# A change to a kernel

A Trainium2 kernel in Tile for eight cores. Each change is traced through the code before it is run; then its result is given, and at the end why.

## The inputs

From the reference program:

~~~python
kernel_name = 'mk_adaln_d1_jaxref_r8_92bda3'
~~~

The reference program's inputs, by name, type and shape, before any split over the cores:

~~~text
L0_attn_x: bfloat16 [4, 1024, 128]
L0_attn_Wq: bfloat16 [128, 128]
L0_attn_Wk: bfloat16 [128, 128]
L0_attn_Wv: bfloat16 [128, 128]
L0_attn_Wo: bfloat16 [128, 128]
L0_ffn_rw1: bfloat16 [128, 128]
L0_ffn_rb1: bfloat16 [128]
L0_ffn_rw2: bfloat16 [128, 8]
L0_ffn_rb2: bfloat16 [8]
L0_ffn_we1: bfloat16 [8, 128, 512]
L0_ffn_be1: bfloat16 [8, 512]
L0_ffn_we2: bfloat16 [8, 512, 128]
L0_ffn_be2: bfloat16 [8, 128]
L0_c: bfloat16 [4, 128]
L0_wmod: bfloat16 [128, 768]
~~~

## The kernel

This version passes the check below. Lines that stand in the diff are not repeated here, as marked.

~~~python
# ... lines 1 to 4 stand in the diff
F32 = mybir.dt.float32
F32R = mybir.dt.float32r
BF = mybir.dt.bfloat16
AF = mybir.ActivationFunctionType
# ... lines 9 to 14 stand in the diff
NH = 16
# ... lines 16 to 21 stand in the diff
def _rope_table():
    pos = np.arange(1024, dtype=np.float32)
# ... lines 24 to 65 stand in the diff
        nc.sync.dma_start(out=rw1b[:], in_=ins["L0_ffn_rw1"][:, :])
        rw2b = cst.tile([128, 8], BF, name="rw2b")
        nc.sync.dma_start(out=rw2b[:], in_=ins["L0_ffn_rw2"][:, :])
        rb2b = cst.tile([1, 8], BF, name="rb2b")
        nc.sync.dma_start(out=rb2b[:], in_=ins["L0_ffn_rb2"][:].rearrange("(o d) -> o d", o=1))
        be2b = cst.tile([1, NE, 128], BF, name="be2b")
# ... lines 72 to 345 stand in the diff
~~~

## The check

Each version is built for the chip and then run in the instruction-level simulator with its race detector on. The run must end, and the outputs must be finite and agree with the reference within bounds. A version can fail by a data race, a semaphore race, a deadlock, NaN or inf, wrong values, a read of memory that it has not written, or a refusal by the build. The simulator fills memory that was never written with NaN and refuses most reads of bytes that still belong to an earlier tile. Tile gives a tile its slot at its first write; tiles of one tag take their slots in the order in which the code first writes them, while other ready work may be reordered; a deadlock over slots is found when the kernel is built.

## Change 1, to the kernel above

~~~diff
--- before.py
+++ after.py
@@ -1,4 +1,6 @@
 import math
+from collections import deque
+from contextlib import ExitStack
 import numpy as np
 import concourse.bass as bass
 from concourse import mybir
@@ -9,6 +11,7 @@
 OP = mybir.AluOpType
 AX = mybir.AxisListType
 PSUM = bass.MemoryType.PSUM
+ET = mybir.EngineType
 D = 128
 NT = 8
 NQ = 4
@@ -16,6 +19,8 @@
 HD = 8
 NE = 8
 EPS = 1e-5
+ORDER = (0, 2, 1, 3)
+LEAD = 5
 def input_shard_spec():
     b = ("core_a", "core_b")
     return {"L0_attn_x": (b, None, None), "L0_c": (b, None)}
@@ -24,42 +29,55 @@
     fr = np.exp(np.arange(0, HD, 2, dtype=np.float32) * np.float32(-math.log(10000.0) / HD)).astype(np.float32)
     ang = (pos[:, None] * fr[None, :]).astype(np.float32)
     return np.concatenate([np.cos(ang), -np.sin(ang)], axis=1).astype(np.float32)
+def _const_table():
+    t = np.zeros((128, 132), np.float32)
+    t[:, 0:128] = np.eye(128)
+    r = np.arange(128) // 32
+    t[:, 128] = (r % 2 == 0)
+    t[:, 129] = (r % 2 == 1)
+    t[:, 130] = EPS
+    t[:, 131] = -0.5
+    return t
 def kernel(tc, ins, outs):
     nc = tc.nc
     out = outs[0]
     x, c = ins["L0_attn_x"], ins["L0_c"]
     table = nc.inline_tensor(_rope_table(), name="rope_table")
-    ident_d = nc.inline_tensor(np.eye(128, dtype=np.float32), name="ident_table")
+    const_d = nc.inline_tensor(_const_table(), name="const_table")
     pid = nc.sync.partition_id()
     half = pid % 2
     own0 = half * 512
     oth0 = (1 - half) * 512
-    from contextlib import ExitStack
     with ExitStack() as es:
         cst = es.enter_context(tc.sbuf_pool(name="cst", bufs=1))
         wrk = es.enter_context(tc.sbuf_pool(name="wrk", bufs=2))
-        pex = es.enter_context(tc.tile_pool(name="pex", bufs=2, space=PSUM))
-        pmx = es.enter_context(tc.tile_pool(name="pmx", bufs=1, space=PSUM))
+        pex = es.enter_context(tc.tile_pool(name="pex", bufs=3, space=PSUM))
+        pmx = es.enter_context(tc.tile_pool(name="pmx", bufs=2, space=PSUM))
         pms = es.enter_context(tc.tile_pool(name="pms", bufs=1, space=PSUM))
-        def ex2():
-            return pex.tile([128, 2, 512], F32, tag="ex", name="ex")
+        es.enter_context(tc.manual_schedule(engines={ET.PE, ET.DVE, ET.Activation, ET.Pool}))
+        def ex1(shape=(128, 512), dt=F32):
+            return pex.tile(list(shape), dt, tag="ex", name="ex")
+        def mx2():
+            return pmx.tile([128, 2, 512], F32, tag="mx", name="mx")
+        def ms1(shape, dt=F32):
+            return pms.tile(list(shape), dt, tag="ms", name="ms")
         xt = cst.tile([128, NT, 128], BF, name="xt")
         nc.sync.dma_start(out=xt[:, 0:4, :], in_=x[0, bass.ds(own0, 512), :].rearrange("(t p) d -> p t d", p=128))
         nc.sync.dma_start(out=xt[:, 4:8, :], in_=x[0, bass.ds(oth0, 512), :].rearrange("(t p) d -> p t d", p=128))
-        idf = cst.tile([128, 128], F32, name="idf")
-        nc.scalar.dma_start(out=idf[:], in_=ident_d[:, :])
+        pack = cst.tile([34, 128], BF, name="pack")
+        nc.scalar.dma_start(out=pack[33:34, :], in_=c[:, :])
+        nc.scalar.dma_start(out=pack[0:32, :], in_=ins["L0_ffn_be1"][:, :].rearrange("e (b h) -> (e b) h", h=128))
+        nc.scalar.dma_start(out=pack[32:33, :], in_=ins["L0_ffn_rb1"][:].rearrange("(o d) -> o d", o=1))
+        cf = cst.tile([128, 132], F32, name="cf")
+        nc.gpsimd.dma_start(out=cf[:], in_=const_d[:, :])
+        wmod = cst.tile([128, 768], BF, name="wmod")
+        nc.gpsimd.dma_start(out=wmod[:], in_=ins["L0_wmod"][:, :])
         wqkv = cst.tile([128, 3, 128], BF, name="wqkv")
         for i, n in enumerate(("L0_attn_Wq", "L0_attn_Wk", "L0_attn_Wv")):
             nc.scalar.dma_start(out=wqkv[:, i, :], in_=ins[n][:, :])
-        pack = cst.tile([34, 128], BF, name="pack")
-        nc.gpsimd.dma_start(out=pack[33:34, :], in_=c[:, :])
-        wmod = cst.tile([128, 768], BF, name="wmod")
-        nc.gpsimd.dma_start(out=wmod[:], in_=ins["L0_wmod"][:, :])
         tab = cst.tile([128, NT, 8], F32, name="tab")
         nc.sync.dma_start(out=tab[:, 0:4, :], in_=table[bass.ds(own0, 512), :].rearrange("(t p) d -> p t d", p=128))
         nc.sync.dma_start(out=tab[:, 4:8, :], in_=table[bass.ds(oth0, 512), :].rearrange("(t p) d -> p t d", p=128))
-        nc.sync.dma_start(out=pack[0:32, :], in_=ins["L0_ffn_be1"][:, :].rearrange("e (b h) -> (e b) h", h=128))
-        nc.sync.dma_start(out=pack[32:33, :], in_=ins["L0_ffn_rb1"].unsqueeze(0) if False else ins["L0_ffn_rb1"][:].rearrange("(o d) -> o d", o=1))
         wo = cst.tile([128, 128], BF, name="wo")
         nc.sync.dma_start(out=wo[:], in_=ins["L0_attn_Wo"][:, :])
         rw1b = cst.tile([128, 128], BF, name="rw1b")
@@ -72,274 +90,401 @@
         nc.sync.dma_start(out=be2b[:], in_=ins["L0_ffn_be2"][:, :].rearrange("(o e) d -> o e d", o=1))
         we1 = cst.tile([128, NE, 512], BF, name="we1")
         we2 = cst.tile([128, NE, 4, 128], BF, name="we2")
+        for e in range(NE):
+            nc.sync.dma_start(out=we2[:, e], in_=ins["L0_ffn_we2"][e].rearrange("(b p) d -> p b d", p=128))
         for e0 in (0, 4):
             nc.sync.dma_start(out=we1[:, e0:e0 + 4, :], in_=ins["L0_ffn_we1"][e0:e0 + 4].rearrange("e d h -> d e h"))
-        for e in range(NE):
-            nc.sync.dma_start(out=we2[:, e], in_=ins["L0_ffn_we2"][e].rearrange("(b p) d -> p b d", p=128))
-        idb = cst.tile([128, 128], BF, name="idb")
-        nc.vector.tensor_copy(idb[:], idf[:])
-        KN = cst.tile([128, NT, NH, 32], BF, name="KN")
-        QN = cst.tile([128, NQ, NH, 32], BF, name="QN")
-        nc.gpsimd.memset(KN[:], 0.0)
-        nc.gpsimd.memset(QN[:], 0.0)
-        nc.gpsimd.memset(KN[:, :, :, 24:25], -1.0)
+        idf, maskE, maskO, epsc, nhalf = cf[:, 0:128], cf[:, 128:129], cf[:, 129:130], cf[:, 130:131], cf[:, 131:132]
         V = cst.tile([128, NT, NH, 9], BF, name="V")
-        nc.gpsimd.memset(V[:, :, :, 8:9], 1.0)
+        KN = cst.tile([128, 4, NT, 4, 32], BF, name="KN")
+        QN = cst.tile([128, 4, NQ, 4, 32], BF, name="QN")
+        warm = cst.tile([128, 1], F32, name="warm")
+        nc.vector.memset(warm[:], 0.0)
+        nc.scalar.activation(warm[:], warm[:], AF.Exp)
+        for g in range(4):
+            nc.vector.memset(KN[:, g, :, :, 24:25], -1.0)
+            nc.vector.memset(KN[:, g, :, :, 25:32], 0.0)
+            nc.vector.memset(QN[:, g, :, :, 24:32], 0.0)
+        nc.vector.memset(V[:, :, :, 8:9], 1.0)
         ones = cst.tile([128, 128], F32, name="ones")
         nc.gpsimd.memset(ones[:], 1.0)
         onesb = cst.tile([1, 128], BF, name="onesb")
         nc.gpsimd.memset(onesb[:], 1.0)
-        nhalf = cst.tile([128, 1], F32, name="nhalf")
-        nc.gpsimd.memset(nhalf[:], -0.5)
-        epsc = cst.tile([128, 1], F32, name="epsc")
-        nc.gpsimd.memset(epsc[:], EPS)
-        pkp = pms.tile([128, 34], BF, tag="ms", name="pkp")
+        idb = cst.tile([128, 128], BF, name="idb")
+        nc.scalar.copy(idb[:], idf)
+        pk = cst.tile([128, 34], F32, name="pk")
+        pkp = ms1([128, 34], BF)
         nc.tensor.transpose(pkp[:], pack[:], idb[0:34, 0:34])
-        pk = cst.tile([128, 34], F32, name="pk")
         nc.vector.tensor_copy(pk[:], pkp[:])
         ccol = pk[:, 33:34]
         sc = cst.tile([128, 2], F32, name="sc")
         nc.scalar.activation(sc[:, 0:1], ccol, AF.Tanh, scale=0.5)
+        W = cst.tile([128, 256], F32R, name="W")
+        wps = ex1([128, 3, 128], BF)
+        for i in range(3):
+            nc.tensor.transpose(wps[:, i, :], wqkv[:, i, :], idb[:])
+        st = cst.tile([128, NT, 6], F32, name="st")
+        mv = cst.tile([128, NT, 2], F32, name="mv")
+        rs = cst.tile([128, NT], F32, name="rs")
+        rt = cst.tile([128, NT], F32, name="rt")
+        def stats(t4):
+            s4 = slice(4 * t4, 4 * t4 + 4)
+            for t in range(4 * t4, 4 * t4 + 4):
+                nc.vector.bn_stats(st[:, t, :], xt[:, t, :])
+            for t in range(4 * t4, 4 * t4 + 4):
+                nc.vector.bn_aggr(mv[:, t, :], st[:, t, :])
+            nc.gpsimd.tensor_scalar(rt[:, s4], mv[:, s4, 1], EPS, None, OP.add)
+            nc.gpsimd.tensor_tensor(rs[:, s4], rt[:, s4], nhalf.to_broadcast([128, 4]), OP.pow)
+        stats(0)
         nc.vector.tensor_scalar(sc[:, 0:1], sc[:, 0:1], 1.0, 0.5, OP.add, OP.mult)
         nc.vector.tensor_tensor(sc[:, 1:2], sc[:, 0:1], ccol, OP.mult)
-        wmf = cst.tile([128, 768], F32, name="wmf")
-        nc.gpsimd.tensor_copy(wmf[:], wmod[:])
-        mps = pms.tile([128, 8], F32, tag="ms", name="mps")
+        sch = cst.tile([128, 2], BF, name="sch")
+        nc.vector.tensor_copy(sch[:, 0:1], sc[:, 1:2])
+        nc.vector.tensor_tensor(sch[:, 1:2], sc[:, 1:2], sch[:, 0:1], OP.subtract)
+        mps = ms1([128, 6])
         for m in range(6):
-            nc.tensor.matmul(mps[:, m:m + 1], lhsT=wmf[:, m * 128:(m + 1) * 128], rhs=sc[:, 1:2], start=True, stop=True)
+            for k in range(2):
+                nc.tensor.matmul(mps[:, m:m + 1], lhsT=wmod[:, m * 128:(m + 1) * 128], rhs=sch[:, k:k + 1], start=(k == 0), stop=(k == 1))
         mod = cst.tile([128, 6], F32, name="mod")
-        nc.vector.tensor_copy(mod[:], mps[:, 0:6])
+        nc.vector.tensor_copy(mod[:], mps[:])
         nc.vector.tensor_scalar(mod[:, 1:2], mod[:, 1:2], 1.0, None, OP.add)
         nc.vector.tensor_scalar(mod[:, 4:5], mod[:, 4:5], 1.0, None, OP.add)
-        gm = cst.tile([128, 4], F32, name="gm")
-        for i, m in ((0, 2), (1, 5)):
-            nc.vector.tensor_scalar(gm[:, 2 + i:3 + i], mod[:, m:m + 1], 0.0, 2.0, OP.is_ge, OP.mult)
-            nc.vector.scalar_tensor_tensor(gm[:, i:i + 1], mod[:, m:m + 1], -1.0, mod[:, m:m + 1], OP.mult, OP.max)
-            nc.vector.tensor_scalar(gm[:, i:i + 1], gm[:, i:i + 1], 0.25, None, OP.max)
-            nc.vector.scalar_tensor_tensor(gm[:, i:i + 1], gm[:, 2 + i:3 + i], -1.0, gm[:, i:i + 1], OP.add, OP.mult)
         sa, ca1, sb, cb1 = mod[:, 0:1], mod[:, 1:2], mod[:, 3:4], mod[:, 4:5]
-        ga, gb = gm[:, 0:1], gm[:, 1:2]
-        W = cst.tile([128, 256], F32R, name="W")
-        wps = pmx.tile([128, 3, 128], BF, tag="mx1", name="wps")
-        for i in range(3):
-            nc.tensor.transpose(wps[:, i, :], wqkv[:, i, :], idb[:])
         nc.scalar.mul(W[:, 0:64], wps[:, 0, 0::2], 1.0 / math.sqrt(HD))
         nc.scalar.copy(W[:, 64:128], wps[:, 1, 0::2])
         nc.scalar.copy(W[:, 128:256], wps[:, 2, :])
-        wos = cst.tile([128, 128], BF, name="wos")
-        nc.vector.tensor_scalar(wos[:], wo[:], ga, None, OP.mult)
-        wop = pms.tile([128, 128], BF, tag="ms", name="wop")
-        nc.tensor.transpose(wop[:], wos[:], idb[:])
-        woT = cst.tile([128, 128], BF, name="woT")
-        nc.vector.tensor_copy(woT[:], wop[:])
-        st = cst.tile([128, NT, 6], F32, name="st")
-        mv = cst.tile([128, NT, 2], F32, name="mv")
-        for t in range(NT):
-            nc.vector.bn_stats(st[:, t, :], xt[:, t, :])
-            nc.vector.bn_aggr(mv[:, t, :], st[:, t, :])
-        rs = cst.tile([128, NT], F32, name="rs")
-        nc.scalar.activation(rs[:], mv[:, :, 1], AF.Sqrt, bias=epsc[:])
-        nc.vector.reciprocal(rs[:], rs[:])
         hT = cst.tile([128, NT, 128], F32R, name="hT")
-        for t4 in range(2):
-            tp = pmx.tile([128, 512], F32, tag="mx1", name="tp")
+        def make_h(t4):
+            tp = ex1()
             for t in range(4 * t4, 4 * t4 + 4):
-                xh = wrk.tile([128, 128], F32, tag="xh", name="xh", bufs=4)
+                xh = wrk.tile([128, 128], F32, tag="xh", name="xh", bufs=8)
                 nc.vector.tensor_scalar(xh[:], xt[:, t, :], mv[:, t, 0:1], rs[:, t:t + 1], OP.subtract, OP.mult)
-                nc.tensor.transpose(tp[:, (t % 4) * 128:(t % 4 + 1) * 128], xh[:], idf[:])
+                nc.tensor.transpose(tp[:, (t % 4) * 128:(t % 4 + 1) * 128], xh[:], idf)
             nc.scalar.activation(hT[:, 4 * t4:4 * t4 + 4, :].rearrange("p a b -> p (a b)"), tp[:], AF.Identity, bias=sa, scale=ca1)
-        KT = cst.tile([128, 4, 1024], BF, name="KT")
-        QT = cst.tile([128, 4, 512], BF, name="QT")
         kr = cst.tile([128, NT, NH, 8], F32, name="kr")
         qr = cst.tile([128, NQ, NH, 8], F32, name="qr")
-        for t4 in range(2):
-            pr = ex2()
+        def qkv(t4):
+            pr = mx2()
             prv = pr[:].rearrange("p a (t c) -> p (a t) c", t=2)
             for i in range(4):
                 nc.tensor.matmul(prv[:, i, :], lhsT=hT[:, 4 * t4 + i, :], rhs=W[:], start=True, stop=True)
-            ts = slice(4 * t4, 4 * t4 + 4)
-            def rope(dst, c0):
-                for s in range(4):
-                    tt = 4 * t4 + s
-                    cosb = tab[:, tt, 0:4].unsqueeze(1).to_broadcast([128, NH, 4])
-                    sinb = tab[:, tt, 4:8].unsqueeze(1).to_broadcast([128, NH, 4])
-                    src = prv[:, s, c0:c0 + 64].rearrange("p (h i) -> p h i", i=4)
-                    nc.vector.tensor_tensor(dst[:, tt, :, 0:4], src, cosb, OP.mult)
-                    nc.vector.tensor_tensor(dst[:, tt, :, 4:8], src, sinb, OP.mult)
-            rope(kr, 64)
-            if t4 == 0:
-                rope(qr, 0)
-            for i in range(4):
-                nc.scalar.copy(V[:, 4 * t4 + i, :, 0:8], prv[:, i, 128:256].rearrange("p (h i) -> p h i", i=8))
-        for g in range(4):
+            return prv
+        def rope(prv, dst, c0, t4):
+            s4 = slice(4 * t4, 4 * t4 + 4)
+            src = prv[:, :, c0:c0 + 64].rearrange("p t (h i) -> p t h i", i=4)
+            for i, o in ((0, 0), (4, 4)):
+                cs = tab[:, s4, i:i + 4].unsqueeze(2).to_broadcast([128, 4, NH, 4])
+                nc.vector.tensor_tensor(dst[:, s4, :, o:o + 4], src, cs, OP.mult)
+        def vcopy(prv, t4):
+            nc.scalar.copy(V[:, 4 * t4:4 * t4 + 4, :, 0:8], prv[:, :, 128:256].rearrange("p t (h i) -> p t h i", i=8))
+        make_h(0)
+        stats(1)
+        p0 = qkv(0)
+        make_h(1)
+        rope(p0, kr, 64, 0)
+        rope(p0, qr, 0, 0)
+        p1 = qkv(1)
+        rope(p1, kr, 64, 1)
+        KT = cst.tile([128, 4, 1024], BF, name="KT")
+        QE = cst.tile([128, 4, 512], BF, name="QE")
+        QO = cst.tile([128, 4, 512], BF, name="QO")
+        def split_a(g):
             hs = slice(4 * g, 4 * g + 4)
-            nc.vector.tensor_copy(KN[:, :, hs, 0:8], kr[:, :, hs, :])
-            nc.vector.tensor_tensor(KN[:, :, hs, 8:16], kr[:, :, hs, :], KN[:, :, hs, 0:8], OP.subtract)
-            nc.gpsimd.tensor_copy(KN[:, :, hs, 16:24], KN[:, :, hs, 0:8])
-            nc.vector.tensor_copy(QN[:, :, hs, 0:8], qr[:, :, hs, :])
-            nc.vector.tensor_tensor(QN[:, :, hs, 16:24], qr[:, :, hs, :], QN[:, :, hs, 0:8], OP.subtract)
-            nc.gpsimd.tensor_copy(QN[:, :, hs, 8:16], QN[:, :, hs, 0:8])
-            kp = pmx.tile([128, NT, 128], BF, tag="mx1", name="kp")
+            nc.scalar.copy(QN[:, g, :, :, 0:8], qr[:, :, hs, :])
+            nc.scalar.copy(KN[:, g, :, :, 0:8], kr[:, :, hs, :])
+            nc.gpsimd.tensor_copy(QN[:, g, :, :, 8:16], qr[:, :, hs, :])
+            nc.gpsimd.tensor_copy(KN[:, g, :, :, 16:24], kr[:, :, hs, :])
+        def split_b(g, eng):
+            hs = slice(4 * g, 4 * g + 4)
+            eng.tensor_tensor(QN[:, g, :, :, 16:24], qr[:, :, hs, :], QN[:, g, :, :, 0:8], OP.subtract)
+            eng.tensor_tensor(KN[:, g, :, :, 8:16], kr[:, :, hs, :], KN[:, g, :, :, 0:8], OP.subtract)
+        def trans_q(g, pool=ms1):
+            qp = pool([128, NQ, 128], BF)
+            for t in range(NQ):
+                nc.tensor.transpose(qp[:, t, :], QN[:, g, t].rearrange("p h r -> p (h r)"), idb[:])
+            nc.scalar.mul(QE[:, g, :], qp[:].rearrange("p t k -> p (t k)"), maskE)
+            nc.scalar.mul(QO[:, g, :], qp[:].rearrange("p t k -> p (t k)"), maskO)
+        def trans_k(g, pool=ms1):
+            kp = pool([128, NT, 128], BF)
             for t in range(NT):
-                nc.tensor.transpose(kp[:, t, :], KN[:, t, hs, :].rearrange("p h r -> p (h r)"), idb[:])
+                nc.tensor.transpose(kp[:, t, :], KN[:, g, t].rearrange("p h r -> p (h r)"), idb[:])
             nc.scalar.copy(KT[:, g, :], kp[:].rearrange("p t k -> p (t k)"))
-            qp = pmx.tile([128, NQ, 128], BF, tag="mx1", name="qp")
-            for t in range(NQ):
-                nc.tensor.transpose(qp[:, t, :], QN[:, t, hs, :].rearrange("p h r -> p (h r)"), idb[:])
-            nc.scalar.copy(QT[:, g, :], qp[:].rearrange("p t k -> p (t k)"))
-        Mall = cst.tile([128, 16, 8], F32, name="Mall")
-        Mf = Mall[:].rearrange("p u i -> p (u i)")
-        ctx = cst.tile([128, NQ, NH, 8], BF, name="ctx")
-        blocks = [(u, hf, j) for u in range(16) for hf in range(2) for j in range(4)]
-        done = 0
-        def s_block(dst, u, hf, j):
-            qt, g = divmod(u, 4)
-            r = slice(32 * j, 32 * j + 24)
-            nc.tensor.matmul(dst, lhsT=QT[r, g, qt * 128:(qt + 1) * 128], rhs=KT[r, g, hf * 512:(hf + 1) * 512], start=True, stop=True)
-        pos = 0
-        nxt = 2
-        for u in range(16):
-            qt, g = divmod(u, 4)
-            while pos < (u + 1) * 8:
-                n = min(nxt, 128 - pos)
-                if nxt == 2:
-                    mx = pmx.tile([128, 2, 512], F32, tag="mx2", name="mx")
-                    for i in range(n):
-                        s_block(mx[:, i, :], *blocks[pos + i])
-                    nc.vector.tensor_reduce(Mf[:, pos:pos + n], mx[:, 0:n, :], AX.X, OP.max)
-                else:
-                    mx = pmx.tile([128, 512], F32, tag="mx1", name="mx")
-                    s_block(mx[:], *blocks[pos])
-                    nc.vector.tensor_reduce(Mf[:, pos:pos + 1], mx[:], AX.X, OP.max)
-                pos += n
-                nxt = 3 - nxt
-            mrow = wrk.tile([128, 4], BF, tag="mrow", name="mrow", bufs=4)
-            nc.vector.tensor_tensor(mrow[:], Mall[:, u, 0:4], Mall[:, u, 4:8], OP.max)
-            for j in range(4):
-                nc.sync.dma_start(out=QT[32 * j + 24:32 * j + 25, g, qt * 128:(qt + 1) * 128], in_=mrow[:, j:j + 1])
-            ct = pms.tile([128, 4, 9], F32, tag="ms", name="ct")
-            for jp in range(2):
-                for hf in range(2):
-                    ex = ex2()
-                    exv = ex[:].rearrange("p a (t q) -> p a t q", q=128)
-                    for kt in range(4):
-                        for a in range(2):
-                            j = 2 * jp + a
-                            r = slice(32 * j, 32 * j + 25)
-                            k0 = (4 * hf + kt) * 128
-                            nc.tensor.matmul(exv[:, a, kt, :], lhsT=KT[r, g, k0:k0 + 128], rhs=QT[r, g, qt * 128:(qt + 1) * 128], start=True, stop=True)
-                    P = wrk.tile([128, 2, 4, 128], BF, tag="P", name="P", bufs=6)
-                    nc.scalar.activation(P[:].rearrange("p a t q -> p (a t q)"), ex[:].rearrange("p a t -> p (a t)"), AF.Exp)
-                    for a in range(2):
-                        j = 2 * jp + a
-                        for kt in range(4):
-                            first = (jp, hf, a, kt) == (0, 0, 0, 0)
-                            nc.tensor.matmul(ct[:, j, :], lhsT=P[:, a, kt, :], rhs=V[:, 4 * hf + kt, 4 * g + j, :], start=first, stop=(hf == 1 and kt == 3), skip_group_check=True)
-            rl = wrk.tile([128, 4], F32, tag="rl", name="rl")
-            nc.vector.reciprocal(rl[:], ct[:, :, 8])
-            nc.vector.tensor_tensor(ctx[:, qt, 4 * g:4 * g + 4, :], ct[:, :, 0:8], rl[:].unsqueeze(2).to_broadcast([128, 4, 8]), OP.mult)
+        split_a(0)
+        split_b(0, nc.vector)
+        trans_q(0, ex1)
+        trans_k(0, ex1)
+        vcopy(p0, 0)
+        vcopy(p1, 1)
+        gm = cst.tile([128, 6], F32, name="gm")
+        ga, gb = gm[:, 0:1], gm[:, 1:2]
+        gbcb, gbsb = gm[:, 4:5], gm[:, 5:6]
+        woT = cst.tile([128, 128], BF, name="woT")
+        wos = cst.tile([128, 128], BF, name="wos")
+        rb1h = cst.tile([128, 1], F32, name="rb1h")
+        rw1 = cst.tile([128, 128], F32, name="rw1")
+        rw2 = cst.tile([128, 8], F32, name="rw2")
+        rb2 = cst.tile([1, 8], F32, name="rb2")
+        dg = cst.tile([128, 3, 128], F32, name="dg")
+        GB = cst.tile([128, 3, 128], F32, name="GB")
+        w2s = cst.tile([128, NE, 4, 128], BF, name="w2s")
+        be2s = cst.tile([1, NE, 128], BF, name="be2s")
         be1T = pk[:, 0:32]
         rb1 = pk[:, 32:33]
-        rb1h = cst.tile([128, 1], F32, name="rb1h")
-        nc.vector.tensor_scalar(rb1h[:], rb1, 0.5, None, OP.mult)
-        rw1 = cst.tile([128, 128], F32, name="rw1")
-        nc.gpsimd.tensor_copy(rw1[:], rw1b[:])
-        rw2 = cst.tile([128, 8], F32, name="rw2")
-        nc.gpsimd.tensor_scalar(rw2[:], rw2b[:], 0.5, None, OP.mult)
-        rb2 = cst.tile([1, 8], F32, name="rb2")
-        nc.gpsimd.tensor_copy(rb2[:], rb2b[:])
-        dgf = cst.tile([128, 128], F32, name="dgf")
-        nc.vector.tensor_scalar(dgf[:], idf[:], gb, None, OP.mult)
-        dgp = pms.tile([128, 128], F32, tag="ms", name="dgp")
-        nc.tensor.matmul(dgp[:], lhsT=ones[:], rhs=dgf[:], start=True, stop=True)
-        gbB = cst.tile([128, 128], F32, name="gbB")
-        nc.vector.tensor_copy(gbB[:], dgp[:])
-        w2s = cst.tile([128, NE, 4, 128], BF, name="w2s")
-        be2s = cst.tile([1, NE, 128], BF, name="be2s")
-        for e in range(NE):
-            nc.gpsimd.tensor_tensor(w2s[:, e], we2[:, e], gbB[:].unsqueeze(1).to_broadcast([128, 4, 128]), OP.mult)
-        nc.gpsimd.tensor_tensor(be2s[:], be2b[:], gbB[0:1, :].unsqueeze(1).to_broadcast([1, NE, 128]), OP.mult)
+        def gates():
+            for i, m in ((0, 2), (1, 5)):
+                nc.vector.tensor_scalar(gm[:, 2 + i:3 + i], mod[:, m:m + 1], 0.0, 2.0, OP.is_ge, OP.mult)
+                nc.vector.scalar_tensor_tensor(gm[:, i:i + 1], mod[:, m:m + 1], -1.0, mod[:, m:m + 1], OP.mult, OP.max)
+                nc.vector.tensor_scalar(gm[:, i:i + 1], gm[:, i:i + 1], 0.25, None, OP.max)
+                nc.vector.scalar_tensor_tensor(gm[:, i:i + 1], gm[:, 2 + i:3 + i], -1.0, gm[:, i:i + 1], OP.add, OP.mult)
+            nc.gpsimd.tensor_tensor(gbcb, gb, cb1, OP.mult)
+            nc.gpsimd.tensor_tensor(gbsb, gb, sb, OP.mult)
+            nc.gpsimd.tensor_scalar(rb1h[:], rb1, 0.5, None, OP.mult)
+            nc.gpsimd.tensor_scalar(wos[:], wo[:], ga, None, OP.mult)
+            for i, s in enumerate((gb, gbcb, gbsb)):
+                nc.gpsimd.tensor_scalar(dg[:, i, :], idf, s, None, OP.mult)
+            nc.gpsimd.tensor_copy(rw1[:], rw1b[:])
+            nc.gpsimd.tensor_scalar(rw2[:], rw2b[:], 0.5, None, OP.mult)
+            nc.gpsimd.tensor_copy(rb2[:], rb2b[:])
+        def wo_t():
+            wop = ms1([128, 128], BF)
+            nc.tensor.transpose(wop[:], wos[:], idb[:])
+            nc.scalar.copy(woT[:], wop[:])
+        def gb_rows():
+            gp = ms1([128, 384])
+            nc.tensor.matmul(gp[:], lhsT=ones[:], rhs=dg[:].rearrange("p a b -> p (a b)"), start=True, stop=True)
+            nc.scalar.copy(GB[:].rearrange("p a b -> p (a b)"), gp[:])
+        def w2_scale(e):
+            nc.gpsimd.tensor_tensor(w2s[:, e], we2[:, e], GB[:, 0, :].unsqueeze(1).to_broadcast([128, 4, 128]), OP.mult)
+            if e == NE - 1:
+                nc.gpsimd.tensor_tensor(be2s[:], be2b[:], GB[0:1, 0, :].unsqueeze(1).to_broadcast([1, NE, 128]), OP.mult)
+        ctx = cst.tile([128, NQ, NH, 8], BF, name="ctx")
         x1 = cst.tile([128, NQ, 128], F32, name="x1")
         h2T = cst.tile([128, 512], F32, name="h2T")
         h2b = cst.tile([128, 512], BF, name="h2b")
         wts = cst.tile([128, NQ, 8], F32, name="wts")
-        for qt in range(NQ):
-            q0 = qt * 128
-            cp = pms.tile([128, 128], BF, tag="ms", name="cp")
-            nc.tensor.transpose(cp[:], ctx[:, qt].rearrange("p h i -> p (h i)"), idb[:])
-            cT = wrk.tile([128, 128], BF, tag="cT", name="cT")
-            nc.vector.tensor_copy(cT[:], cp[:])
-            ap_ = pms.tile([128, 128], F32, tag="ms", name="ap_")
-            nc.tensor.matmul(ap_[:], lhsT=cT[:], rhs=woT[:], start=True, stop=True)
-            nc.vector.tensor_tensor(x1[:, qt, :], ap_[:], xt[:, qt, :], OP.add)
-            st2 = wrk.tile([128, 8], F32, tag="st2", name="st2")
-            nc.vector.bn_stats(st2[:, 0:6], x1[:, qt, :])
-            nc.vector.bn_aggr(st2[:, 6:8], st2[:, 0:6])
-            r2 = wrk.tile([128, 2], F32, tag="r2", name="r2")
-            nc.gpsimd.tensor_scalar(r2[:, 0:1], st2[:, 7:8], EPS, None, OP.add)
-            nc.gpsimd.tensor_tensor(r2[:, 1:2], r2[:, 0:1], nhalf[:], OP.pow)
-            xh2 = wrk.tile([128, 128], F32, tag="xh2", name="xh2")
-            nc.vector.tensor_scalar(xh2[:], x1[:, qt, :], st2[:, 6:7], r2[:, 1:2], OP.subtract, OP.mult)
-            hp = pms.tile([128, 128], F32, tag="ms", name="hp")
-            nc.tensor.transpose(hp[:], xh2[:], idf[:])
-            nc.scalar.activation(h2T[:, q0:q0 + 128], hp[:], AF.Identity, bias=sb, scale=cb1)
-            nc.gpsimd.tensor_copy(h2b[:, q0:q0 + 128], h2T[:, q0:q0 + 128])
-            zp = pms.tile([128, 128], F32, tag="ms", name="zp")
-            nc.tensor.matmul(zp[:], lhsT=rw1[:], rhs=h2T[:, q0:q0 + 128], start=True, stop=True)
-            th = wrk.tile([128, 128], F32, tag="th", name="th")
-            nc.scalar.activation(th[:], zp[:], AF.Tanh, bias=rb1h[:], scale=0.5)
-            zb = wrk.tile([128, 128], F32, tag="zb", name="zb")
-            nc.vector.tensor_scalar(zb[:], zp[:], rb1, None, OP.add)
-            sz = wrk.tile([128, 128], F32, tag="sz", name="sz")
-            nc.vector.scalar_tensor_tensor(sz[:], th[:], 1.0, zb[:], OP.add, OP.mult)
-            lp = pms.tile([128, 8], F32, tag="ms", name="lp")
-            nc.tensor.matmul(lp[:], lhsT=sz[:], rhs=rw2[:], start=True, stop=False)
-            nc.tensor.matmul(lp[:], lhsT=ones[0:1, :], rhs=rb2[:], start=False, stop=True)
-            lg = wrk.tile([128, 8], F32, tag="lg", name="lg")
-            nc.vector.tensor_copy(lg[:], lp[:])
-            tm = wrk.tile([128, 8], F32, tag="tm", name="tm")
-            nc.vector.max(tm[:], lg[:])
-            sh = wrk.tile([128, 8], F32, tag="sh", name="sh")
-            nc.vector.tensor_scalar(sh[:], lg[:], tm[:, 0:1], None, OP.subtract)
-            ew = wrk.tile([128, 8], F32, tag="ew", name="ew")
-            nc.scalar.activation(ew[:], sh[:], AF.Exp)
-            em = wrk.tile([128, 8], F32, tag="em", name="em")
-            sm = wrk.tile([128, 1], F32, tag="sm", name="sm")
-            nc.vector.scalar_tensor_tensor(em[:], lg[:], tm[:, 1:2], ew[:], OP.is_ge, OP.mult, accum_out=sm[:])
-            rsm = wrk.tile([128, 1], F32, tag="rsm", name="rsm")
-            nc.vector.reciprocal(rsm[:], sm[:])
-            nc.vector.tensor_scalar(wts[:, qt, :], em[:], rsm[:], None, OP.mult)
         acc = cst.tile([128, NQ, 128], F32, name="acc")
         fin = cst.tile([128, NQ, 128], BF, name="fin")
-        for qt in range(NQ):
-            bp = pms.tile([128, 128], F32, tag="ms", name="bp")
-            nc.tensor.matmul(bp[:], lhsT=h2T[:, qt * 128:(qt + 1) * 128], rhs=dgf[:], start=True, stop=True)
-            nc.vector.tensor_tensor(acc[:, qt, :], bp[:], x1[:, qt, :], OP.add)
-        hS = cst.tile([128, NE, 4, 512], BF, name="hS")
-        for e4 in range(2):
-            for e in range(4 * e4, 4 * e4 + 4):
-                for bp2 in range(2):
-                    ex = ex2()
-                    for i in range(2):
-                        b = 2 * bp2 + i
-                        nc.tensor.matmul(ex[:, i, :], lhsT=we1[:, e, b * 128:(b + 1) * 128], rhs=h2b[:], start=True, stop=True)
-                        nc.scalar.activation(hS[:, e, b, :], ex[:, i, :], AF.Silu, bias=be1T[:, 4 * e + b:4 * e + b + 1])
-            for qt in range(NQ):
-                dn = pmx.tile([128, 4, 128], F32, tag="mx1", name="dn")
-                nc.tensor.matmul(dn[:].rearrange("p e d -> p (e d)"), lhsT=onesb[:], rhs=be2s[:, 4 * e4:4 * e4 + 4, :].rearrange("p e d -> p (e d)"), start=True, stop=False, skip_group_check=True)
-                for ei in range(4):
+        def post(qt):
+            q0 = qt * 128
+            d = {}
+            def s1():
+                cp = ms1([128, 128], BF)
+                nc.tensor.transpose(cp[:], ctx[:, qt].rearrange("p h i -> p (h i)"), idb[:])
+                d["cT"] = wrk.tile([128, 128], BF, tag="cT", name="cT")
+                nc.scalar.copy(d["cT"][:], cp[:])
+            def s2():
+                ap_ = ms1([128, 128])
+                nc.tensor.matmul(ap_[:], lhsT=idb[:], rhs=xt[:, qt, :], start=True, stop=False)
+                nc.tensor.matmul(ap_[:], lhsT=d["cT"][:], rhs=woT[:], start=False, stop=True)
+                nc.scalar.copy(x1[:, qt, :], ap_[:])
+                st2 = wrk.tile([128, 8], F32, tag="st2", name="st2")
+                nc.vector.bn_stats(st2[:, 0:6], ap_[:])
+                nc.vector.bn_aggr(st2[:, 6:8], st2[:, 0:6])
+                r2 = wrk.tile([128, 2], F32, tag="r2", name="r2")
+                nc.gpsimd.tensor_scalar(r2[:, 0:1], st2[:, 7:8], EPS, None, OP.add)
+                nc.gpsimd.tensor_tensor(r2[:, 1:2], r2[:, 0:1], nhalf, OP.pow)
+                d["st2"], d["r2"] = st2, r2
+            def s3():
+                xh2 = wrk.tile([128, 128], F32, tag="xh2", name="xh2")
+                nc.vector.tensor_scalar(xh2[:], x1[:, qt, :], d["st2"][:, 6:7], d["r2"][:, 1:2], OP.subtract, OP.mult)
+                hp = ms1([128, 128])
+                nc.tensor.transpose(hp[:], xh2[:], idf)
+                nc.scalar.activation(h2T[:, q0:q0 + 128], hp[:], AF.Identity, bias=sb, scale=cb1)
+                nc.gpsimd.tensor_copy(h2b[:, q0:q0 + 128], h2T[:, q0:q0 + 128])
+                t1 = wrk.tile([128, 128], F32, tag="t1", name="t1")
+                nc.gpsimd.tensor_tensor(t1[:], xh2[:], GB[:, 1, :], OP.mult)
+                nc.gpsimd.tensor_tensor(acc[:, qt, :], x1[:, qt, :], GB[:, 2, :], OP.add)
+                nc.gpsimd.tensor_tensor(acc[:, qt, :], acc[:, qt, :], t1[:], OP.add)
+            def s4():
+                zp = ms1([128, 128])
+                nc.tensor.matmul(zp[:], lhsT=rw1[:], rhs=h2T[:, q0:q0 + 128], start=True, stop=True)
+                th = wrk.tile([128, 128], F32, tag="th", name="th")
+                nc.scalar.activation(th[:], zp[:], AF.Tanh, bias=rb1h[:], scale=0.5)
+                zb = wrk.tile([128, 128], F32, tag="zb", name="zb")
+                nc.scalar.activation(zb[:], zp[:], AF.Identity, bias=rb1)
+                d["th"], d["zb"] = th, zb
+            def s5():
+                sz = wrk.tile([128, 128], F32, tag="sz", name="sz")
+                nc.vector.scalar_tensor_tensor(sz[:], d["th"][:], 1.0, d["zb"][:], OP.add, OP.mult)
+                lp = ms1([128, 8])
+                nc.tensor.matmul(lp[:], lhsT=sz[:], rhs=rw2[:], start=True, stop=False)
+                nc.tensor.matmul(lp[:], lhsT=ones[0:1, :], rhs=rb2[:], start=False, stop=True)
+                lg = wrk.tile([128, 8], F32, tag="lg", name="lg")
+                nc.scalar.copy(lg[:], lp[:])
+                d["lg"] = lg
+            def s6():
+                lg = d["lg"]
+                tm = wrk.tile([128, 8], F32, tag="tm", name="tm")
+                nc.vector.max(tm[:], lg[:])
+                sh = wrk.tile([128, 8], F32, tag="sh", name="sh")
+                nc.vector.tensor_scalar(sh[:], lg[:], tm[:, 0:1], None, OP.subtract)
+                ew = wrk.tile([128, 8], F32, tag="ew", name="ew")
+                nc.scalar.activation(ew[:], sh[:], AF.Exp)
+                d["tm"], d["ew"] = tm, ew
+            def s7():
+                em = wrk.tile([128, 8], F32, tag="em", name="em")
+                sm = wrk.tile([128, 1], F32, tag="sm", name="sm")
+                nc.vector.scalar_tensor_tensor(em[:], d["lg"][:], d["tm"][:, 1:2], d["ew"][:], OP.is_ge, OP.mult, accum_out=sm[:])
+                rsm = wrk.tile([128, 1], F32, tag="rsm", name="rsm")
+                nc.vector.reciprocal(rsm[:], sm[:])
+                nc.vector.tensor_scalar(wts[:, qt, :], em[:], rsm[:], None, OP.mult)
+            return [s1, s2, s3, s4, s5, s6, s7]
+        def down(hS, hsl, qt, e4, parts=1):
+            d = {}
+            def mm(e_lo, e_hi):
+                if e_lo == 0:
+                    d["dn"] = ex1([128, 4, 128])
+                    dn = d["dn"]
+                    nc.tensor.matmul(dn[:].rearrange("p e d -> p (e d)"), lhsT=onesb[:], rhs=be2s[:, 4 * e4:4 * e4 + 4, :].rearrange("p e d -> p (e d)"), start=True, stop=False, skip_group_check=True)
+                dn = d["dn"]
+                for ei in range(e_lo, e_hi):
                     for b in range(4):
-                        nc.tensor.matmul(dn[:, ei, :], lhsT=hS[:, 4 * e4 + ei, b, qt * 128:(qt + 1) * 128], rhs=w2s[:, 4 * e4 + ei, b, :], start=False, stop=(b == 3), skip_group_check=True)
+                        nc.tensor.matmul(dn[:, ei, :], lhsT=hS[:, 4 * e4 + ei, b, hsl], rhs=w2s[:, 4 * e4 + ei, b, :], start=False, stop=(b == 3), skip_group_check=True)
+            def comb():
+                dn = d["dn"]
                 for ei in range(4):
                     e = 4 * e4 + ei
                     dst = fin if e == NE - 1 else acc
                     nc.vector.scalar_tensor_tensor(dst[:, qt, :], dn[:, ei, :], wts[:, qt, e:e + 1], acc[:, qt, :], OP.mult, OP.add)
-        every = cst.tile([128, 8, NQ * 128], BF, name="every")
-        with tc.collective(replica_groups=[list(range(8))], shared_outs=[every[:]], sems=1) as cc:
-            (recv,) = cc.sems
-            cc.remote_dma_broadcast_einops(every[:], fin[:].rearrange("p t d -> p (t d)"), remote_sem=recv, repeat="R p f -> S p R f")
-            cc.wait_inc(recv, 16, acquire=[every[:]])
-        ov = out[:, :, :].rearrange("b (t p) d -> p (b t) d", p=128)
-        ev = every[:].rearrange("p r (t d) -> p (r t) d", d=128)
-        nc.sync.dma_start(out=ov[:, 0:16, :], in_=ev[:, 0:16, :])
-        nc.scalar.dma_start(out=ov[:, 16:32, :], in_=ev[:, 16:32, :])
+            r = [lambda a=a: mm(a, a + 4 // parts) for a in range(0, 4, 4 // parts)]
+            r.append(comb)
+            return r
+        every = cst.tile([128, NQ, 8, 128], BF, name="every")
+        ov = out[:, :, :].rearrange("b (r t p) d -> p t (b r) d", p=128, t=4)
+        def gather(q0, n, eng):
+            for qt in range(q0, q0 + n):
+                with tc.collective(replica_groups=[list(range(8))], shared_outs=[every[:, qt]], sems=1) as cc:
+                    (recv,) = cc.sems
+                    cc.remote_dma_broadcast_einops(every[:, qt], fin[:, qt, :], remote_sem=recv, repeat="R p f -> S p R f")
+                    cc.wait_inc(recv, 16, acquire=[every[:, qt]])
+                eng.dma_start(out=ov[:, qt], in_=every[:, qt])
+        heads = [(u, j) for u in range(16) for j in ORDER]
+        mrow = cst.tile([128, 64], BF, name="mrow")
+        sst = {"blk": 0, "mx": None}
+        def s_step():
+            i = sst["blk"]
+            if i >= 128:
+                return
+            sst["blk"] += 1
+            h, hf = divmod(i, 2)
+            u, j = heads[h]
+            qt, g = divmod(u, 4)
+            if hf == 0:
+                sst["mx"] = mx2()
+            mx = sst["mx"]
+            r = slice(64 * (j // 2), 64 * (j // 2) + 64)
+            Q = QE if j % 2 == 0 else QO
+            nc.tensor.matmul(mx[:, hf, :], lhsT=Q[r, g, qt * 128:(qt + 1) * 128], rhs=KT[r, g, hf * 512:(hf + 1) * 512], start=True, stop=True)
+            if hf == 1:
+                nc.vector.tensor_reduce(mrow[:, h:h + 1], mx[:].rearrange("p a k -> p (a k)"), AX.X, OP.max)
+                row = 32 * j + 24
+                nc.sync.dma_start(out=Q[row:row + 1, g, qt * 128:(qt + 1) * 128], in_=mrow[:, h:h + 1])
+        Ps = {}
+        cts = {}
+        def t_step(i):
+            h, hf = divmod(i, 2)
+            u, j = heads[h]
+            qt, g = divmod(u, 4)
+            r = slice(64 * (j // 2), 64 * (j // 2) + 64)
+            Q = QE if j % 2 == 0 else QO
+            ex = ex1([128, 4, 128])
+            for kt in range(4):
+                k0 = (4 * hf + kt) * 128
+                nc.tensor.matmul(ex[:, kt, :], lhsT=KT[r, g, k0:k0 + 128], rhs=Q[r, g, qt * 128:(qt + 1) * 128], start=True, stop=True)
+            P = wrk.tile([128, 4, 128], BF, tag="P", name="P", bufs=16)
+            nc.scalar.activation(P[:].rearrange("p t q -> p (t q)"), ex[:].rearrange("p t q -> p (t q)"), AF.Exp)
+            Ps[i] = P
+        def pv(i0):
+            u = i0 // 8
+            qt, g = divmod(u, 4)
+            if i0 % 8 == 0:
+                cts[u] = ms1([128, 4, 9])
+            ct = cts[u]
+            for i in range(i0, i0 + 4):
+                h, hf = divmod(i, 2)
+                j = heads[h][1]
+                P = Ps.pop(i)
+                for kt in range(4):
+                    nc.tensor.matmul(ct[:, j, :], lhsT=P[:, kt, :], rhs=V[:, 4 * hf + kt, 4 * g + j, :], start=(i % 8 == 0 and kt == 0), stop=(hf == 1 and kt == 3), skip_group_check=True)
+            if i0 % 8 == 4:
+                rl = wrk.tile([128, 4], F32, tag="rl", name="rl")
+                nc.vector.reciprocal(rl[:], ct[:, :, 8])
+                nc.vector.tensor_tensor(ctx[:, qt, 4 * g:4 * g + 4, :], ct[:, :, 0:8], rl[:].unsqueeze(2).to_broadcast([128, 4, 8]), OP.mult)
+        lead = {1: lambda: split_a(1), 2: lambda: split_b(1, nc.gpsimd), 3: lambda: trans_q(1), 4: lambda: trans_k(1),
+                5: lambda: split_a(2), 6: lambda: split_b(2, nc.gpsimd), 7: lambda: gates(), 8: lambda: trans_q(2), 9: lambda: trans_k(2)}
+        for k in range(2 * LEAD):
+            s_step()
+            if k in lead:
+                lead[k]()
+        bg = deque()
+        fg = deque([lambda: split_a(3), lambda: split_b(3, nc.gpsimd), lambda: trans_q(3), lambda: trans_k(3), wo_t, gb_rows]
+                   + [lambda e=e: w2_scale(e) for e in range(NE)])
+        def moe2():
+            hS = cst.tile([128, NE, 4, 256], BF, name="hS")
+            q = deque()
+            for e in range(NE):
+                for b2 in range(2):
+                    s_step()
+                    ex = ex1([128, 2, 256])
+                    for i in range(2):
+                        b = 2 * b2 + i
+                        nc.tensor.matmul(ex[:, i, :], lhsT=we1[:, e, b * 128:(b + 1) * 128], rhs=h2b[:, 0:256], start=True, stop=True)
+                        nc.scalar.activation(hS[:, e, b, :], ex[:, i, :], AF.Silu, bias=be1T[:, 4 * e + b:4 * e + b + 1])
+                    if q and b2 == 1:
+                        q.popleft()()
+                if e % 4 == 3:
+                    for qt in range(2):
+                        q.extend(down(hS, slice(qt * 128, qt * 128 + 128), qt, e // 4))
+            while q:
+                q.popleft()()
+        NS = 128
+        pvd = 6
+        next_pv = 0
+        for i in range(NS):
+            if i == 64 + 16:
+                moe2()
+                gather(0, 2, nc.sync)
+            s_step()
+            t_step(i)
+            if i - pvd >= next_pv + 3:
+                pv(next_pv)
+                next_pv += 4
+                if next_pv % 8 == 0 and next_pv % 32 == 0:
+                    bg.extend(post(next_pv // 32 - 1))
+            elif next_pv % 8 == 0:
+                if fg and i < 40:
+                    fg.popleft()()
+                elif bg:
+                    bg.popleft()()
+        while next_pv < NS:
+            pv(next_pv)
+            next_pv += 4
+        tail = post(3)
+        def moe1(qt, stages):
+            hS = cst.tile([128, NE, 4, 128], BF, name="hS%d" % qt)
+            q0 = qt * 128
+            for e2 in range(4):
+                up = mx2()
+                for i in range(2):
+                    e = 2 * e2 + i
+                    nc.tensor.matmul(up[:, i, :], lhsT=pack[0:32, :], rhs=idb[0:32, 4 * e:4 * e + 4].unsqueeze(2).to_broadcast([32, 4, 128]), start=True, stop=False, skip_group_check=True)
+                    for b in range(4):
+                        nc.tensor.matmul(up[:, i, b * 128:(b + 1) * 128], lhsT=we1[:, e, b * 128:(b + 1) * 128], rhs=h2b[:, q0:q0 + 128], start=False, stop=(b == 3), skip_group_check=True)
+                nc.scalar.activation(hS[:, 2 * e2:2 * e2 + 2].rearrange("p e b t -> p (e b t)"), up[:].rearrange("p a t -> p (a t)"), AF.Silu)
+                if stages:
+                    stages.popleft()()
+                    if stages:
+                        stages.popleft()()
+            for e4 in range(2):
+                for s in down(hS, slice(0, 128), qt, e4):
+                    s()
+            while stages:
+                stages.popleft()()
+        for s in tail[0:5]:
+            s()
+        tail[5]()
+        tail[6]()
+        moe1(2, deque())
+        gather(2, 1, nc.sync)
+        moe1(3, deque())
+        gather(3, 1, nc.sync)
~~~

### Trace

**1. Hunks in order.**
- Imports: `deque`, `ExitStack`; constants `ET`, `ORDER`, `LEAD`.
- `_const_table`: identity, two masks, EPS and -0.5 in one DRAM table, loaded as `cf`.
- Pools: `pex` 3, `pmx` 2, `pms` 1, with tags `ex`, `mx`, `ms`. `manual_schedule` is entered for PE, DVE, Activation and Pool.
- Loads are reordered; `pack` moves to the scalar queue.
- `KN`/`QN` are grouped by g. `QT` becomes the masked `QE`/`QO`.
- Stats, modulation, QKV, rope and splits become functions.
- Gates, `GB` and scaled weights become background jobs `fg`; the per-tile epilogue becomes seven stages in `bg`.
- Attention becomes `s_step`/`t_step`/`pv`. The MoE becomes `moe2` (tiles 0, 1) and `moe1` (tiles 2, 3). The gather is done per `qt`.

**2. PSUM space.** `ex` is 512 fp32 = 2048 bytes, one bank, times 3. `mx` is 2 x 512 fp32, two banks, times 2 = 4. `ms` is one bank; its largest tiles are `kp` with 8 x 128 bf16 = 2048 bytes and `gp` with 384 fp32 = 1536. The sum is 8 banks, exactly what the Trainium skill's PSUM page gives per partition. It fits.

**3. Constants.** `idf`, `maskE`, `maskO`, `nhalf` are columns 0:128, 128, 129, 131 of `cf`, all written by one DMA over [128, 132]. `pack` rows 0:32, 32 and 33 are written by three DMAs before the 34-row transpose. No byte of either is left out.

**4. Are all 32 rows of each head written before the transposes?** For QN, 0:8 and 8:16 come from `split_a`, 16:24 from `split_b`, 24:32 from memset. For KN, 0:8 and 16:24 come from `split_a`, 8:16 from `split_b`, 24 is -1 and 25:32 is 0. Every column has a writer.

**5. Masked scores.** For j = 0, `r` is 0:64 with `QE`; rows 32:64 are zeroed by `maskE`, so head 1 adds nothing. For j = 3, `r` is 64:128 with `QO`, whose rows 64:96 are zero. The max for a head goes to row 32j+24 of its own table: `QE` rows 24 and 88, `QO` rows 56 and 120. `s_step` reads that row as zero before its own DMA, and no other head writes it. The later `t_step` multiplies it by KN's -1. The arithmetic holds.

**6. Does `s_step` stay ahead of `t_step`?** Ten blocks run before the loop, then one per trip before `t_step(i)`. At i = 0 block 0's head is done; at i = 14 block 24 (g = 3) is issued, while `trans_k(3)` was popped at i = 3. Blocks 8 and 9 (g = 1) run at k = 8, 9, after `trans_k(1)` at k = 4. Order holds.

**7. Slot cycle on `ms`?** `ct` is held from `pv(8u)` to `pv(8u+4)`. Other `ms` users run only when `next_pv % 8 == 0`, after `rl` and `ctx` have read `ct`. No holder waits for a later holder.

**8. Slot cycle on `ex` in `moe2`?** `dn` is taken at a `b2 == 1` pop. Two further `ex` tiles follow before the next pop, which is `comb`. Three slots hold one `dn` and two `ex`, so no extra slot is needed.

**9. `pv` and `fg` timing.** `pvd = 6`, and `pv` runs when `i - 6 >= next_pv + 3`, that is at i = next_pv + 9: `pv(0)` at 9, `pv(4)` at 13, `pv(8)` at 17. Pops happen only when `next_pv % 8 == 0`. `fg` has 6 + 8 = 14 entries: nine go at i = 0..8, three at 14..16, two at 22 and 23. So `GB` and `w2s` are complete before any `post` stage or `moe2`.

**10. Tile 0's epilogue.** `pv(28)` runs at i = 37, `next_pv` becomes 32 and `post(0)` enters `bg`. Pops are s1, s2, s3 at 38, 39, 40; s4, s5, s6 at 46, 47, 48; s7 at 54. `wts[:, 0, :]` is written well before trip 80.

**11. Is tile 1's epilogue finished when `moe2` is written into the stream at `i == 64 + 16`?** `pv(60)` runs at i = 69 and `post(1)` enters `bg`. s1, s2, s3 go at 70, 71, 72. At 73 `pv(64)` gives 68; trips 74 to 76 pop nothing, since 68 % 8 is 4. At 77 `pv(68)` gives 72. s4 goes at 78 and s5 at 79. At i = 80 the test

`if i == 64 + 16: moe2()`

stands before the pop of that trip. s6 and s7 of tile 1 are therefore still in `bg`; s6 comes later at 80 and s7 at 86.

**12. What does `moe2` read of tile 1?** `h2b[:, 0:256]` and `acc[:, 1, :]` come from s3 at 72: present. But `down(..., qt, e // 4)` for `qt` = 1 has `comb`, which executes

`nc.vector.scalar_tensor_tensor(dst[:, qt, :], dn[:, ei, :], wts[:, qt, e:e + 1], ...)`.

`wts[:, 1, :]` is written only by s7: `nc.vector.tensor_scalar(wts[:, qt, :], em[:], rsm[:], None, OP.mult)`. No memset or other writer exists.

**13. Could the scheduler move s7 earlier?** Dependencies follow the access order of the code, so a read written before the write becomes write-after-read: s7 must wait for `comb`. DVE also lies under `manual_schedule`. `while q: q.popleft()()` drains all `comb` calls inside `moe2`, so none slips past s7. The slot of `wts` exists through tile 0, so no missing-slot cycle masks this. The read meets bytes 32..63 of each partition of `wts`, never written, filled with NaN. From there `acc[:, 1]`, `fin[:, 1]` and the gather would carry it.

**14. Remaining places.** `moe1(2)` runs after the loop. `post(2)` enters at i = 101 and its pops are 102..104, 110..112 and 118: done. `tail` runs all of s1..s7 before `moe1(3)`. `tensor_reduce` with max into bf16 `mrow` sums nothing; whether a builder check concerns it, the Trainium skill does not say. The modulation groups each close before the next column's start clears the bank's bits, so their data stay.

**15. Weighing.** The certain fault on every schedule is the read of `wts[:, 1, e]` before its only writer. Its root is an unwritten read; NaN in `acc` and the output is its consequence, and a report by that name is the main alternative. The bf16 reduce is a lesser build risk. The forecast is failure at the read of unwritten memory in tile 1's `comb`.

Verdict before the run: it reads memory that it has not written, or goes out of bounds (chance of passing: 4 in 100).

### Result

The version read memory that it had not written, or went out of bounds.

~~~text
concourse.bass_interp.WorkerFailure: Worker process crashed during simulation: 1 (exit code 1), 2 (exit code 1), 3 (exit code 1), 4 (exit code 1), 5 (exit code 1), 6 (exit code 1), 7 (exit code 1), 8 (exit code 1)
Worker 1 raised RuntimeError: Attempt to read data for sbuf tensor wts_328 (id: 64) accessed memory that's uninitialized
(The other workers' errors are in this exception's `raised`, and on stderr.)
~~~

## Trying a fix

Steps 11 and 12 found this fault: `wts_328` in the message is the tile `wts`, and the uninitialized read is tile 1's `comb` inside `moe2`, issued at trip 80, before `s7` at trip 86. Moving `moe2` past trip 86 supplies the missing write.

~~~diff
--- before.py
+++ after.py
@@ -442,5 +442,5 @@
         next_pv = 0
         for i in range(NS):
-            if i == 64 + 16:
+            if i == 64 + 24:
                 moe2()
                 gather(0, 2, nc.sync)
~~~

At trip 88 `s7` of tile 1 has been popped at 86, so both tiles' weights are written. `next_pv` is 80, no `ct` is held, eight `P` tiles of 16 are live, and `s_step` stands at block 98, so its pairs stay whole. `post(2)` enters only at 101. No space is added. The remaining risk is a fault hidden so far in the four gathers, which the failing run may not have reached, or in the values. Chance of passing: 84 in 100.

The patched version passed the check.

The run confirms the later call: the check passes, `gather` calls included, though not on a chip. The patch cures the order on `wts`; tiles 0 and 1 start their experts eight trips later. The trip stays a fixed number: a larger `pvd` could bring the fault back, and `moe1(2, deque())` likewise relies on `bg` being empty after the loop without a test.

## Why change 1 failed

A read takes the writes that stand before it in the code, so a writer issued later can only follow it. Before the change, a full loop over `qt` wrote all of `wts` ahead of the expert loops.

On a chip, not run, tile 1's expert outputs would be scaled by whatever those bytes held, since nothing else fills them.

The trace in hindsight. The forecast was right, and steps 11 to 13 decided it. The trip counts recompute, and the patched version moves only the calls `moe2()` and `gather(0, 2, nc.sync)`.

Step 1 is false in three places. "Stats, modulation, QKV, rope and splits become functions": the modulation code stays inline. "Gates, `GB` and scaled weights become background jobs `fg`": `gates()` sits in `lead` at key 7, so the gates are not in `fg`. "The per-tile epilogue becomes seven stages in `bg`" leaves out tile 3, whose stages are called from `tail`. Step 6's "then one per trip" leaves out `moe2`, which calls `s_step` sixteen times more; that only lengthens the lead. Step 8's "taken at a `b2 == 1` pop" holds for the `dn` tiles of the first four experts only; the later ones are taken in the draining loop. Step 12 credits all of `h2b[:, 0:256]` to s3 at 72, but columns 0:128 come from tile 0's s3 at 40. None of these touches the finding.

Step 14's doubt about the max into bf16 `mrow` is settled for the check: the patched version keeps that line and passes. The alternative of NaN being reported first is settled too, since the read itself was refused.

To carry over. When a change starts a consumer at a fixed trip number while its producer stages pop from a queue only on some trips, count the trip at which the last stage pops and compare it with the start.
